# A change to a kernel

A Trainium2 kernel in raw Bass. Each change is traced through the code before it is run; then its result is given, and at the end why.

## The inputs

From the reference program:

~~~python
kernel_name = 'mk_macaron_d1_jaxref_r4_d4a4eb'
~~~

The reference program's inputs, by name, type and shape:

~~~text
L0_attn_x: float32 [2, 2048, 256]
L0_attn_norm_w: float32 [256]
L0_attn_W_in: float32 [1024, 256]
L0_attn_conv_w: float32 [512, 1, 4]
L0_attn_conv_b: float32 [512]
L0_attn_W_dt: float32 [512, 512]
L0_attn_b_dt: float32 [512]
L0_attn_W_B: float32 [16, 512]
L0_attn_W_C: float32 [16, 512]
L0_attn_A_log: float32 [512, 16]
L0_attn_D_param: float32 [512]
L0_attn_W_out: float32 [256, 512]
L0_attn_residual_scale: float32 []
L0_ffn_w1: float32 [1024, 256]
L0_ffn_b1: float32 [1024]
L0_ffn_w2: float32 [256, 1024]
L0_ffn_b2: float32 [256]
~~~

## The kernel

This version passes the check below. Parts that the changes do not touch are left out, as marked.

~~~python
import math
from collections import namedtuple
from contextlib import ExitStack
import concourse.bass as bass
from concourse import mybir
F32 = mybir.dt.float32
F32R = mybir.dt.float32r
ALU = mybir.AluOpType
ACT = mybir.ActivationFunctionType
AX = mybir.AxisListType
P = 128
B, L, D = 2, 2048, 256
E = 512
N = 16
H = 1024
TAPS = 4
KD, KE, KH = D // P, E // P, H // P
TT = 256
TILES = L // TT
G = B * TT // P
COLS = B * TT
S = 10
W = S + 1
ROWS = KE * B * N
CB = 12
CT = CB * S
BLOCKS = -(-L // S)
# ... lines 28 to 30 left out
A_HALF = 5.0
DTA_HALF = 8.0
SHARP = 0.5
# ... lines 34 to 40 stand in the diff
    own, first, second = areas
    RING, GF, XT = 4, 4, 3
    LAST = TILES - 1
    psT, psR, psD = banks[:, 0:2], banks[:, 2:6], banks[:, 6:8]
    psN = psT.rearrange("p k (h d) -> p (k h) d", d=D)
# ... lines 46 to 65 left out
    bcs = second.put("bcs", [2 * N, COLS])
# ... lines 67 to 81 left out
        sem(n) for n in ("raw1_in", "raw2_in", "w1n_in", "w2n_in", "b_in", "p_in", "padded"))
    filled, consts, set_up, pad_zero, halo_done = (
        sem(n) for n in ("filled", "consts", "set_up", "pad_zero", "halo_done"))
    signs, sums, means = (sem(n) for n in ("signs", "sums", "means"))
    xn_ready, t1_done, hi_ready, lo_ready = (sem(n) for n in ("xn_ready", "t1_done", "hi_ready", "lo_ready"))
    ring_done, ring_read = sem("ring_done"), sem("ring_read")
# ... lines 88 to 92 left out
    th_ready, dt_ready, u_ready = sem("th_ready"), sem("dt_ready"), sem("u_ready")
    r_out, sg_out, bc_out, dt_out, u_out = (sem(n) for n in ("r_out", "sg_out", "bc_out", "dt_out", "u_out"))
    x_in = [sem(f"x_in{q}") for q in range(XT)]
    xc_out = [sem(f"xc_out{q}") for q in range(2)]
    order = [("up", i, m) for i in range(2) for m in range(KH)]
    for i in range(TILES):
# ... lines 99 to 109 stand in the diff
        return bass.ds(i * TT, TT)
    def store(sp, name, tile, done, i):
        sp.dma_start(dram[name][:, :, steps(i)],
                     tile.rearrange("p a (b t) -> p (a b) t", b=B)).then_inc(done, 16)
    def store_dt_u(sp, i):
        sp.wait_ge(dt_ready, i + 1)
# ... lines 116 to 121 stand in the diff
            dve.wait_ge(dt_out, 16 * i)
        dve.tensor_scalar(dt[:], v[:], DT_HALF / SHARP, DT_MID, ALU.mult, ALU.add).then_inc(dt_ready, 1)
        dve.wait_ge(dt_ready, i + 1)
        if i >= 1:
            dve.wait_ge(u_out, 16 * i)
        dve.tensor_tensor(u[:], dt[:], xc[:, i % 2], ALU.mult).then_inc(u_ready, 1)
    def sync(sp, scan, post):
# ... lines 129 to 142 left out
            sp.dma_start(dram["bc"][:, :, steps(i)],
                         bcs[:].rearrange("p (b t) -> p b t", b=B)).then_inc(bc_out, 16)
# ... lines 145 to 152 left out
        for dst, src in ((win[:], dram["winT"].rearrange("(k p) m -> p k m", p=P)),
                         (convw[:], dram["convw"]), (convb[:], dram["convb"]),
                         (normw[:], dram["normw"]), (bdt[:], dram["bdt"]),
                         (wdt[:], dram["wdtT"].rearrange("(k p) m -> p k m", p=P)),
                         (wbc[:], dram["wbcT"].rearrange("(k p) m -> p k m", p=P))):
# ... lines 158 to 162 left out
        sp.dma_start(dram["dt"][:, :, L:LP], zero).then_inc(padded, 16)
        sp.dma_start(dram["u"][:, :, L:LP], zero).then_inc(padded, 16)
        sp.dma_start(dram["bc"][:, :, L:LP], zero[0:2 * N, 0:B, :]).then_inc(padded, 16)
        for b in range(B):
            sp.dma_start(dram["ub"][b, L:L + S].rearrange("t v x -> (t v) x"),
                         pad[0:S * SPLITS].rearrange("p a c -> p (a c)")[:, 0:ROW]).then_inc(padded, 16)
        store_r(0)
        for i in range(TILES):
            if i + XT < TILES:
                load_x(i + XT, 0, 1)
            if i >= 1:
                store_bc(i - 1)
# ... lines 175 to 180 stand in the diff
            store(sp, "sg", sg[:], sg_out, i)
            if i >= 1:
                store_dt_u(sp, i - 1)
            if i == 4:
                scan.load_piece(sp, 0)
            if i < LAST:
# ... lines 187 to 192 stand in the diff
                scan.load_first(sp)
        store_bc(LAST)
    def gpsimd(pool, scan):
        pool.memset(w.ident[:], 0.0).then_inc(filled, 1)
        pool.memset(w.mhalf[:], -0.5).then_inc(filled, 1)
        pool.wait_ge(filled, 2)
        pool.affine_select(out=w.ident[:], in_=w.ident[:], compare_op=ALU.not_equal, fill=1.0,
# ... lines 200 to 205 left out
        def norm2(i):
# ... lines 207 to 218 left out
            pool.tensor_tensor(s2[:], ln2.mv[:, :, 0], ln2.rs[:], ALU.mult).then_inc(ln2_steps, 1)
            pool.wait_ge(ln2_steps, 2 * i + 2)
            for k in range(G):
                pool.tensor_scalar(r[:, k, :], x1[:, k, :], s1[:, k:k + 1], s2[:, k:k + 1],
                                   ALU.mult, ALU.subtract).then_inc(r_ready, 1)
        rstd1(0)
        rstd1(1)
        norm2(0)
        for i in range(TILES):
            if i + 2 < TILES:
# ... lines 229 to 236 stand in the diff
            if n >= RING:
                pe.wait_ge(ring_read, n - RING + 1)
            return psR[:, n % RING, :]
        def turn_xn(i):
            pe.wait_ge(xn_ready, G * (i + 1))
            for k in range(KD):
                for q in range(G):
                    mm = pe.transpose(psT[:, k, q * P:(q + 1) * P], xn[:, q, k * P:(k + 1) * P], w.ident[:])
                mm.then_inc(t1_done, 1)
        def up(i):
            pe.wait_ge(hi_ready, KD * (i + 1))
            pe.wait_ge(lo_ready, KD * (i + 1))
            for m in range(KH):
                out = fill(("up", i, m))
                for k in range(KD):
                    for half in range(2):
                        mm = pe.matmul(out, w.s1[:, k, m * P:(m + 1) * P], xT[:, half, k, :],
                                       start=(k == 0 and half == 0), stop=(k == KD - 1 and half == 1))
                mm.then_inc(ring_done, 1)
        def down(i):
# ... lines 257 to 260 left out
            for d in range(KD):
                for k in range(KH):
                    if d == 0:
                        pe.wait_ge(split_lo, KH * i + k + 1)
                    for half in range(2):
                        mm = pe.matmul(psD[:, d, :], w.s2[:, k, d * P:(d + 1) * P], g[:, half, k, :],
                                       start=(k == 0 and half == 0), stop=(k == KH - 1 and half == 1))
                mm.then_inc(dn_done, 1)
        def turn_y(i):
# ... lines 270 to 272 left out
            for q in range(G):
                for d in range(KD):
                    mm = pe.transpose(psN[:, q, d * P:(d + 1) * P], yT[:, d, q * P:(q + 1) * P], w.ident[:])
            mm.then_inc(t2_done, 1)
        def turn_zn(i):
            pe.wait_ge(zn_ready, G * (i + 1))
            pe.wait_ge(x1_ready, i + 1)
            for k in range(KD):
                for q in range(G):
                    mm = pe.transpose(psT[:, k, q * P:(q + 1) * P], zn[:, q, k * P:(k + 1) * P], w.ident[:])
                mm.then_inc(t3_done, 1)
        def project(i, kind, m0):
            for m in range(KE):
                out = fill((kind, i, m))
                for k in range(KD):
                    mm = pe.matmul(out, win[:, k, (m0 + m) * P:(m0 + m + 1) * P], zT[:, k, :],
                                   start=(k == 0), stop=(k == KD - 1))
                mm.then_inc(ring_done, 1)
        def project_dt(i, m0, m1):
            for m in range(m0, m1):
                out = fill(("dt", i, m))
                for k in range(KE):
                    mm = pe.matmul(out, wdt[:, k, m * P:(m + 1) * P], xc[:, i % 2, k, :],
                                   start=(k == 0), stop=(k == KE - 1))
                mm.then_inc(ring_done, 1)
        def project_bc(i):
            out = fill(("bc", i, 0))
            for k in range(KE):
# ... lines 301 to 306 stand in the diff
        up(0)
        turn_xn(1)
        pe.wait_ge(signs, 2)
# ... lines 310 to 313 left out
        for i in range(TILES):
            turn_zn(i)
            if i >= 1:
# ... lines 317 to 322 stand in the diff
                turn_xn(i + 2)
            project(i, "gate", KE)
            if i < LAST:
                down(i + 1)
            pe.wait_ge(xc_ready, 2 * (i + 1))
            project_dt(i, 0, 1)
            if i < LAST:
# ... lines 330 to 337 stand in the diff
            act.wait_ge(ring_done, n + 1)
            return psR[:, n % RING, :]
        def high_x(i):
            for k in range(KD):
                act.wait_ge(t1_done, KD * i + k + 1)
                act.activation(xT[:, 0, k, :], psT[:, k, :], ACT.Copy).then_inc(hi_ready, 1)
        def gelus(i, m0, m1):
            for m in range(m0, m1):
                src = held(("up", i, m))
                if i * KH + m >= GF:
                    act.wait_ge(split_lo, i * KH + m - GF + 1)
                act.activation(gf[:, m % GF, :], src, ACT.Gelu, bias=w.b1[:, m:m + 1],
                               scale=w.a1[:, m:m + 1]).then_inc(ring_read, 1)
# ... lines 351 to 361 left out
        def copy_x(i, m0, m1):
            act.wait_ge(halo_done, i + 1)
            for m in range(m0, m1):
                src = held(("x", i, m))
# ... lines 366 to 375 left out
        def silu_gate(i):
            if i >= 1:
                act.wait_ge(sg_out, 16 * i)
            for m in range(KE):
                src = held(("gate", i, m))
                act.activation(sg[:, m, :], src, ACT.Silu).then_inc(ring_read, 1)
        def softplus(i, m0, m1):
            if i >= 1:
                act.wait_ge(dt_ready, i)
            for m in range(m0, m1):
                src = held(("dt", i, m))
                act.activation(v[:, m, :], src, ACT.Softplus, bias=bdt[:, m:m + 1]).then_inc(ring_read, 1)
        def tanh_v(i):
            act.wait_ge(ring_read, use["dt", i, KE - 1] + 1)
            act.activation(v[:], v[:], ACT.Tanh, scale=SHARP / (DT_HALF + 1e-8),
                           bias=dtbias[:]).then_inc(th_ready, 1)
        def copy_bc(i):
            src = held(("bc", i, 0))
            if i == LAST:
# ... lines 395 to 401 stand in the diff
        act.dma_start(w1n[:, 4:8], dram["w1"][H // 2:H].rearrange("(m p) k -> p m k", p=P)).then_inc(w1n_in, 16)
        act.wait_ge(raw1_in, 32)
# ... lines 404 to 418 left out
        for i in range(TILES):
            copy_z(i)
# ... lines 421 to 431 stand in the diff
                copy_x(i, 1, 2)
                scan.tanhs(act, 0, 16, 18)
# ... lines 434 to 439 stand in the diff
            if i + 2 < TILES:
                high_x(i + 2)
            silu_xc(i)
            silu_gate(i)
            if i < LAST:
# ... lines 445 to 447 left out
            if i < LAST:
# ... lines 449 to 452 left out
            if i < LAST - 1:
                softplus(i, 0, KE)
            if i == LAST - 1:
                act.wait_ge(t2_done, TILES)
                act.wait_ge(x1_ready, TILES)
                scan.tanhs(act, 0, 0, 8)
                softplus(i, 0, KE)
        scan.tanhs(act, 0, 33, 52)
        scan.squares(act, 0)
        scan.squares(act, 1)
# ... lines 463 to 469 stand in the diff
            if i >= 1:
                dve.wait_ge(t1_done, KD * i)
            for k in range(G):
                dve.tensor_scalar(xn[:, k, :], xt[:, i % XT, k, :], ln1.mv[:, k, 0:1], ln1.rs[:, k:k + 1],
                                  ALU.subtract, ALU.mult).then_inc(xn_ready, 1)
# ... lines 475 to 512 left out
        def convolve(i):
# ... lines 514 to 516 left out
            for c0 in range(0, KE, 2):
                for tap in range(TAPS):
                    for c in (c0, c0 + 1):
# ... lines 520 to 524 left out
                        src = xbuf[:, c, :, tap:tap + TT]
# ... lines 526 to 554 left out
        dve.tensor_scalar(w.b2[:], w.b2[:], 0.5, None, ALU.mult).then_inc(means, 1)
# ... lines 556 to 562 left out
        for i in range(TILES):
            if i + 2 < TILES:
# ... lines 565 to 571 stand in the diff
            if i + 2 < TILES:
                low_x(i + 2)
            if i < LAST:
                residual(i + 1)
            if i >= 1:
# ... lines 577 to 587 stand in the diff
UNITS = NB * B
QB = 4
QUADS = -(-NB // QB)
CQ = CB // QB
NCH = KE * N
RING = 4
DB = 16
GR = NCH // DB
# ... lines 596 to 598 left out
DRING = 6
URING = 4
# ... lines 601 to 608 stand in the diff
    return FB if c == 0 else DB
# ... lines 610 to 625 stand in the diff
    ones = own.put("sc_ones", [P, P])
    sq = own.put("sc_sq", [P, B, NCH])
    ss = own.put("sc_ss", [P, B])
    qs = own.put("qs", [P, B])
    rc = own.put("rc", [P, B])
    u0 = own.put("u0", [P, KE * B, 2])
    b0 = own.put("b0", [P, B, N, 2])
    tb = first.put("tb", [P, DB, DB, B, GR, S])
    decay = second.put("decay", [P, DRING, NCH * W])
    h = second.put("h", [P, 2, B, NCH, W])
    hc = second.put("hc", [P, 2, ROWS, QB * S])
    assert second.offset <= pre.dt_place
# ... lines 638 to 645 stand in the diff
    bc_in = [sem(f"bc_in{q}") for q in range(RING)]
# ... lines 647 to 654 stand in the diff
    y_out = [sem(f"y_out{q}") for q in range(2)]
    def inp(m):
        return psI[m % B].rearrange("p (r e) -> p r e", e=W)
    HR = NCH // 2
    def state(m):
        return h[:, (m // B) % 2, m % B]
    def tanh_rows(c, r):
        k, i = r // GR, r % GR
        held = tb[:, 0:blocks_of(c), k] if c % 2 == 0 else tb[:, k, 0:blocks_of(c)]
        return held[:, :, :, i, :]
# ... lines 665 to 667 left out
    def tile_of(t):
        return min(t // TT, TILES - 1)
    def relayout(sp, c):
        sp.wait_ge(pre.bc_out, 16 * (tile_of((c + 1) * CT) + 1))
        for b in range(B):
            sp.dma_start(
                dram["blk"][c * CB:(c + 1) * CB, b, :, :].rearrange("k n t -> n k t"),
                dram["bc"][N:2 * N, b, c * CT:(c + 1) * CT].rearrange("n (k t) -> n k t", t=S)
# ... lines 676 to 689 stand in the diff
                     dram["ub"][b, j * S + 1:(j + 1) * S + 1].rearrange("t v x -> (t v) x")
                     ).then_inc(ub_in[m % URING], 16)
    def load_first(sp):
# ... lines 693 to 697 left out
        for b in range(B):
            sp.dma_start(b0[:, b], dram["bc"][0:N, b:b + 1, 0:2].rearrange("n b t -> b n t")
                         .broadcast_to([P, N, 2])).then_inc(s_in, 16)
# ... lines 701 to 704 left out
    def load_units(sp):
        sp.wait_ge(ub_zero, URING)
        for m in range(URING):
# ... lines 708 to 755 stand in the diff
        n = P // S * S
        dve.tensor_reduce(residue[:], w.ident[:, 0:n].rearrange("p (k r) -> p r k", r=S), AX.X, ALU.add
                          ).then_inc(mask_steps, 1)
        dve.wait_ge(mask_steps, 1)
        dve.tensor_tensor(residue[:, 0:P - n], residue[:, 0:P - n], w.ident[:, n:P], ALU.add).then_inc(mask_steps, 1)
        dve.memset(mask[:], 0.0).then_inc(ub_zero, 1)
        dve.wait_ge(mask_steps, 2)
        dve.wait_ge(ub_zero, URING + 1)
        for g in range(S // 2):
            shift = (g * P - 1) % S
            dve.tensor_copy(mask[:, g, 1:1 + shift], residue[:, S - shift:S]).then_inc(mask_steps, 1)
            dve.tensor_copy(mask[:, g, 1 + shift:W], residue[:, 0:S - shift]).then_inc(mask_steps, 1)
    def sync(sp, pre, post):
        def store_y(c, quads):
            sp.wait_ge(y_copied, c * CQ + quads)
            sp.dma_start(dram["y"][:, :, c * CT:c * CT + quads * QB * S],
                         yc[:, c % 2, :, 0:quads * QB * S]).then_inc(y_out[c % 2], 16)
        after = {piece_unit(k) // 2: k for k in range(B, PIECES)}
        for j in range(NB):
            c, k = j // CB, j % CB
            dc, dk = chunk_of(j)
# ... lines 777 to 793 stand in the diff
                if j > 0:
                    sp.wait_ge(hc_ready, 2 * j * B)
                load_bc(sp, j + RING - 1)
            if k == QB + 2 and c > 0:
                store_y(c - 1, CQ)
            if dc == DCHUNKS - 1 and dk in (3, 5, 6, 8, 10, 11, 13, 14):
                sp.wait_ge(decay_ready, (j - 1) * B)
                post.fetch(sp, dk // 10, {3: "y", 5: "xc", 6: "sg", 8: "r", 10: "y", 11: "xc", 13: "sg", 14: "r"}[dk])
        last = (QUADS - 1) // CQ
        if (NB - 1) % CB < QB + 2:
            store_y(last - 1, CQ)
        store_y(last, QUADS - last * CQ)
    def gpsimd(pool):
# ... lines 807 to 813 left out
        def weigh(m, x):
            j, b = m // B, m % B
            pl, kh = j // QB, KE // 2
# ... lines 817 to 819 left out
            if b == 0 and x == 0 and j % QB == 0 and pl >= 2:
                pool.wait_ge(y_summed, pl - 1)
            pool.tensor_tensor(
                hc[:, pl % 2, x * kh * B * N:(x + 1) * kh * B * N, j % QB * S:(j % QB + 1) * S]
                .rearrange("p (c b n) e -> p c b n e", c=kh, b=B)[:, :, b],
# ... lines 825 to 831 stand in the diff
        pool.wait_ge(pre.sg_out, 16 * TILES)
        pool.wait_ge(pre.xc_out[0], 16 * TILES // 2)
        pool.wait_ge(pre.u_ready, TILES - 1)
        for m in range(UNITS):
            if B <= m + 1 < UNITS:
# ... lines 837 to 844 stand in the diff
            pe.wait_ge(sq_ready, m + 1)
            if m >= 1:
                pe.wait_ge(q_held, m)
            pe.matmul(psQ[:, b:b + 1], ones[:], ss[:, b:b + 1], start=True, stop=True).then_inc(sum_ready, 1)
        def inputs(m):
            pe.wait_ge(ub_in[m % URING], 16 * (m // URING + 1))
            for c in range(KE):
                if m >= B and c % (KE // 2) == 0:
                    pe.wait_ge(h_ready[c // (KE // 2)], m + 1)
                mm = pe.matmul(psI[m % B][:, c * N * W:(c + 1) * N * W], ub[m % URING][:, c * P:(c + 1) * P],
                               ub[m % URING][:, E:], start=True, stop=True)
            mm.then_inc(inp_ready, 1)
# ... lines 857 to 868 stand in the diff
        pieces = {piece_unit(k): k for k in range(B, PIECES)}
        each = N // (QB * B)
        pe.wait_ge(consts, 1)
        pe.wait_ge(pre.zT_ready, KD * TILES)
        pe.wait_ge(pre.yT_ready, KD * TILES)
        pe.wait_ge(ut_lo, B)
        inputs(0)
        inputs(1)
        pe.wait_ge(pre.ring_read, len(pre.order))
        for m in range(B):
            total(m)
# ... lines 880 to 897 stand in the diff
        act.wait_ge(a_in, 16)
        act.activation(a16[:], a16[:], ACT.Tanh, scale=SHARP / (A_HALF + 1e-8)).then_inc(a_steps, 1)
        act.wait_ge(a_steps, 1)
        act.activation(a16[:], a16[:], ACT.Exp, scale=A_HALF / SHARP).then_inc(a_steps, 1)
    def decay_scale(dve):
        dve.wait_ge(a_steps, 2)
        dve.tensor_scalar(a16[:], a16[:], -SHARP / (DTA_HALF + 1e-8), None, ALU.mult).then_inc(a_steps, 1)
    def tanhs(act, c, lo, hi):
        if lo == 0:
            act.wait_ge(dt_in[c % 2], 16 * (c // 2 + 1))
            if c == 0:
                act.wait_ge(a_steps, 3)
        for r in range(lo, hi):
            if c >= 1 and r // GR < blocks_of(c - 1):
                act.wait_ge(decay_ready, (first_of(c - 1) + r // GR + 1) * B)
            k = r // N
            act.activation(
                tanh_rows(c, r),
                dtc[:, c % 2, k * B:(k + 1) * B, 0:blocks_of(c) * S].rearrange("p b (k e) -> p k b e", e=S),
                ACT.Tanh, scale=a16[:, r:r + 1]).then_inc(tanh_done, 1)
    def squares(act, m):
# ... lines 919 to 925 left out
    def scalar(act, pre):
        def decays(m):
# ... lines 928 to 933 left out
            act.activation(
                decay[:, m % DRING].rearrange("p (g i e) -> p g i e", g=DB, e=W)[:, :, :, 1:],
                tanh_block(j, b), ACT.Exp, scale=DTA_HALF / SHARP).then_inc(decay_ready, 1)
        def copy_y(p):
# ... lines 938 to 949 stand in the diff
            if c + 1 >= DCHUNKS:
                return c + 1, []
            half = [k * GR + i for i in range(GR)][m % B * 2:m % B * 2 + 2]
            if k == blocks_of(c) - 1:
                half = [k * GR + i for i in range(GR)] if m % B == 0 else []
            if m == 0:
                half = list(range(GR)) + half
            spare = FB * GR + m - 1
            if c == 0 and FB * GR <= spare < NCH:
                half.append(spare)
            return c + 1, half
        pieces = {piece_unit(k): k for k in range(B, PIECES)}
        for m in range(AHEAD):
            decays(m)
        for m in range(UNITS):
            c, rows = rows_at(m)
            if m == 1:
                act.wait_ge(pre.r_out, 32 * TILES)
            if m + B < UNITS:
                squares(act, m + B)
            for r in rows:
# ... lines 971 to 980 stand in the diff
        def clamp(m):
            b = m % B
            dve.wait_ge(sum_ready, m + 1)
            dve.tensor_scalar(qs[:, b:b + 1], psQ[:, b:b + 1], 3.0e38, 1.0, ALU.min, ALU.max).then_inc(q_held, 1)
        def carry(m):
# ... lines 986 to 988 left out
            dve.tensor_scalar(inp(m)[:, :, 0], state(m - B)[:, :, S], rc[:, b:b + 1], None, ALU.mult
                              ).then_inc(carry_ready, 1)
        def scan(m, x):
# ... lines 992 to 996 left out
            half = slice(x * HR * W, (x + 1) * HR * W)
# ... lines 998 to 1005 left out
        for b in range(B):
            for x in range(2):
                kh = slice(x * KE // 2, (x + 1) * KE // 2)
                dve.tensor_tensor(
# ... lines 1010 to 1012 left out
                    b0[:, b, :, 0].unsqueeze(1).broadcast_to([P, KE // 2, N]),
                    ALU.mult).then_inc(h_ready[x], 1)
        dve.wait_ge(zeroed, 1)
        pre.dt_u(dve, TILES - 1)
        pieces = {piece_unit(k): k for k in range(B, PIECES)}
        clamp(0)
        clamp(1)
        for m in range(UNITS):
            carry(m)
            scan(m, 0)
# ... lines 1023 to 1038 stand in the diff
    own, first, second = areas
    GF, MID, LAST = 4, 6, TILES - 1
    psT, psX, psM, psD = banks[:, 0:2], banks[:, 2:4].rearrange("p k (h d) -> p (k h) d", d=D), banks[:, 4:6], banks[:, 6:8]
    dpar = own.put("dpar", [P, KE])
    rscale = own.put("rscale", [P, 1])
    ln = Rows(own, sem, "q_ln")
    ys, xc, sg, r = [], [], [], []
    for q in range(2):
        ys.append(first.put(f"q_ys{q}", [P, KE, COLS]))
        xc.append(first.put(f"q_xc{q}", [P, KE, COLS]))
# ... lines 1049 to 1065 left out
    stored = [sem(f"stored{q}") for q in range(2)]
    def steps(i):
        return bass.ds(i * TT, TT)
# ... lines 1069 to 1121 left out
    def project(pe, i, q, k0, k1):
# ... lines 1123 to 1128 left out
        for k in range(k0, k1):
            mm = pe.matmul(psX[:, q, :], ys[i % 2][:, k, q * P:(q + 1) * P], wout[:, k, :],
# ... lines 1131 to 1133 left out
    def tensor(pe):
        def turn_xn(i):
            pe.wait_ge(xn_ready, G * (i + 1))
            for k in range(KD):
                for q in range(G):
                    mm = pe.transpose(psT[:, k, q * P:(q + 1) * P], xn[:, q, k * P:(k + 1) * P], w.ident[:])
                mm.then_inc(t1_done, 1)
        def up(i, m0, m1):
            pe.wait_ge(hi_ready, KD * (i + 1))
            pe.wait_ge(lo_ready, KD * (i + 1))
            for m in range(m0, m1):
                if i * KH + m >= 2:
                    pe.wait_ge(gelu_done, i * KH + m - 1)
                for k in range(KD):
                    for half in range(2):
                        mm = pe.matmul(psM[:, m % 2, :], w.s1[:, k, m * P:(m + 1) * P], xT[:, half, k, :],
# ... lines 1150 to 1318 left out
    def put(self, name, shape, dtype=F32):
        place = self.part(-(-4 * math.prod(shape[1:]) // 32) * 32)
        return self.nc.alloc_sbuf_tensor_at(name, shape, dtype, offset=place)
# ... lines 1322 to 1333 left out
        self.ident = area.put("w_ident", [P, P])
# ... lines 1335 to 1349 left out
def build(nc, dram, out):
    def scratch(name, shape):
        return nc.dram_tensor(f"scratch_{name}", shape, F32, kind="Internal").ap()
    dram = dict(dram)
# ... lines 1354 to 1360 left out
    dram["ub"] = nc.dram_tensor("scratch_ub", (B, L + 2 * S, SPLITS, ROW), F32, kind="Internal").ap()
    dram["r"] = scratch("r", (B, L, D))
    with ExitStack() as ctx:
        def sem(name):
            return ctx.enter_context(nc.semaphore(name))
        start = -(-nc.sbuf_base // 64) * 64
        own = Area(nc, start, nc.sbuf_usable_end - start)
# ... lines 1368 to 1370 left out
        banks = ctx.enter_context(nc.psum_tensor("banks", [P, 8, COLS], F32))
        w = FfnWeights(own)
        pre = pre_stage(nc, dram, w, areas(), banks, sem)
        scan = scan_stage(nc, dram, w, areas(), banks, sem, pre)
# ... lines 1375 to 1402 left out
def kernel(L0_attn_x, L0_attn_norm_w, L0_attn_W_in, L0_attn_conv_w, L0_attn_conv_b, L0_attn_W_dt, L0_attn_b_dt,
# ... lines 1404 to 1424 left out
    arrays, dram = {}, {}
    for name, x in ins.items():
        x = np.ascontiguousarray(x)
        arrays[f"in_{name}"] = x
        dram[name] = nc.dram_tensor(f"in_{name}", x.shape, mybir.dt.from_np(x.dtype), kind="ExternalInput").ap()
# ... lines 1430 to 1433 left out
~~~

## The check

Each version is built for the chip and then run in the instruction-level simulator with its race detector on. The run must end, and the outputs must be finite and agree with the reference within bounds. A version can fail by a data race, a semaphore race, a deadlock, NaN or inf, wrong values, a read of memory that it has not written, or a refusal by the build. The simulator fills memory that was never written with NaN and refuses most reads of bytes that still belong to an earlier tile.

## Change 1, to the kernel above

~~~diff
--- before.py
+++ after.py
@@ -34,7 +34,7 @@
 CLAMP = 20.0
 FIRST = 80 * 1024
 SECOND = 88160
-Pre = namedtuple("Pre", """sync gpsimd tensor scalar vector dt_u store_dt_u order turn_of
+Pre = namedtuple("Pre", """sync gpsimd tensor scalar vector dt_u store_last stored order turn_of
     ring_done ring_read sg_out xc_out r_out u_out dt_out bc_out u_ready r_ready x1_ready t2_done t3_done conv_steps xc_ready
     zT_ready yT_ready dt_place""")
 def pre_stage(nc, dram, w, areas, banks, sem):
@@ -99,11 +99,13 @@
         if i >= 1:
             order.append(("bc", i - 1, 0))
         order += [("x", i, m) for m in range(KE)]
+        if i >= 1:
+            order.append(("bt", i - 1, 0))
         if 1 <= i < LAST:
             order += [("up", i + 1, m) for m in range(KH)]
         order += [("gate", i, m) for m in range(KE)]
         order += [("dt", i, m) for m in range(KE)]
-    order.append(("bc", TILES - 1, 0))
+    order += [("bc", TILES - 1, 0), ("bt", TILES - 1, 0)]
     use = {what: n for n, what in enumerate(order)}
     CONV = KE * TAPS
     def steps(i):
@@ -116,6 +118,14 @@
         store(sp, "dt", dt[:], dt_out, i)
         sp.wait_ge(u_ready, i + 1)
         store(sp, "u", u[:], u_out, i)
+    def store_last(sp, k):
+        name, tile, ready, done = ("dt", dt, dt_ready, dt_out) if k < KE else ("u", u, u_ready, u_out)
+        c = k % KE
+        sp.wait_ge(ready, LAST + 1)
+        sp.dma_start(dram[name][:, c * B:(c + 1) * B, steps(LAST)],
+                     tile[:, c, :].rearrange("p (b t) -> p b t", b=B)).then_inc(done, 16)
+    def stored(i):
+        return 16 * (i + 1) if i < LAST else 16 * (LAST + KE)
     def dt_u(dve, i):
         dve.wait_ge(th_ready, i + 1)
         if i >= 1:
@@ -175,6 +185,8 @@
             if i in (6, 7):
                 scan.load_piece(sp, i - 5)
                 scan.store_piece(sp, i - 6)
+            if i >= 2:
+                scan.store_b(sp, i - 2, 0, G)
             sp.wait_ge(xc_ready, 2 * (i + 1))
             store(sp, "xc", xc[:, i % 2], xc_out[i % 2], i)
             sp.wait_ge(ring_read, use["gate", i, KE - 1] + 1)
@@ -187,6 +199,7 @@
                 store_r(i + 1)
             else:
                 scan.load_units(sp)
+                scan.store_b(sp, LAST - 1, 0, G)
             if i == 3:
                 post.load_params(sp)
                 sp.wait_ge(padded, 80)
@@ -229,8 +242,8 @@
                 rstd1(i + 2)
             if i + 1 < TILES:
                 norm2(i + 1)
-            if i in (6, 7):
-                scan.mask_piece(pool, i - 6)
+            if i >= 1:
+                scan.spread_b(pool, i - 1, 0, G)
     def tensor(pe, scan):
         def fill(what):
             n = use[what]
@@ -301,6 +314,12 @@
                 mm = pe.matmul(out[0:2 * N, :], wbc[:, k, :], xc[:, i % 2, k, :],
                                start=(k == 0), stop=(k == KE - 1))
             mm.then_inc(ring_done, 1)
+        def turn_b(i):
+            out = fill(("bt", i, 0))
+            pe.wait_ge(ring_read, use["bc", i, 0] + 1)
+            for q in range(G):
+                mm = pe.transpose(out[:, q * N:(q + 1) * N], bcs[0:N, q * P:(q + 1) * P], w.ident[0:N, 0:N])
+            mm.then_inc(ring_done, 1)
         pe.wait_ge(consts, 1)
         turn_xn(0)
         pe.wait_ge(signs, 1)
@@ -317,6 +336,8 @@
                 project_bc(i - 1)
             pe.wait_ge(zT_ready, KD * (i + 1))
             project(i, "x", 0)
+            if i >= 1:
+                turn_b(i - 1)
             if 1 <= i < LAST:
                 up(i + 1)
             if i + 2 < TILES:
@@ -330,8 +351,9 @@
                 turn_y(i + 1)
             project_dt(i, 1, KE)
             if i in (5, 6):
-                scan.turn_piece(pe, i - 5, psD.rearrange("p k c -> p (k c)"))
+                scan.turn_piece(pe, i - 5, psD[:, 0], 0, KE)
         project_bc(LAST)
+        turn_b(LAST)
     def scalar(act, scan, post):
         def held(what):
             n = use[what]
@@ -395,7 +417,13 @@
                 act.wait_ge(ring_read, use["bc", i, 0])
             if i >= 1:
                 act.wait_ge(bc_out, 16 * i)
+                act.wait_ge(ring_done, use["bt", i - 1, 0] + 1)
             act.activation(bcs[:], src[0:2 * N, :], ACT.Copy).then_inc(ring_read, 1)
+        def copy_bt(i):
+            src = held(("bt", i, 0))
+            if i == LAST:
+                act.wait_ge(ring_read, use["bt", i, 0])
+            scan.copy_bt(act, i, src[:, 0:G * N], ring_read)
         act.dma_start(xt[:, 0, 2:4, :], dram["x"][1, steps(0), :].rearrange("(h p) d -> p h d", p=P)
                       ).then_inc(x_in[0], 16)
         act.dma_start(raw1[:, 1], dram["w1T"][P:2 * P]).then_inc(raw1_in, 16)
@@ -421,11 +449,13 @@
             if i == LAST:
                 scan.tanhs(act, 0, 8, 14)
             if i in (6, 7):
-                scan.high_piece(act, i - 6, psD.rearrange("p k c -> p (k c)"))
+                scan.high_piece(act, i - 6, psD[:, 0], 0, E)
             if i >= 1:
                 copy_bc(i - 1)
             if i < LAST:
                 copy_x(i, 0, KE)
+                if i >= 1:
+                    copy_bt(i - 1)
             else:
                 copy_x(i, 0, 1)
                 scan.tanhs(act, 0, 14, 16)
@@ -434,6 +464,7 @@
                 copy_x(i, 2, 3)
                 scan.tanhs(act, 0, 18, 20)
                 copy_x(i, 3, KE)
+                copy_bt(i - 1)
                 scan.tanhs(act, 0, 20, 33)
             if 1 <= i < LAST:
                 gelus(i + 1, 0, KH)
@@ -463,7 +494,9 @@
         softplus(LAST, 0, KE)
         tanh_v(LAST)
         copy_bc(LAST)
-        scan.tanhs(act, 0, 52, KE * N)
+        scan.tanhs(act, 0, 52, 54)
+        copy_bt(LAST)
+        scan.tanhs(act, 0, 54, KE * N)
     def vector(dve, scan, post):
         def apply1(i):
             dve.wait_ge(ln1.rstd_ready, i + 1)
@@ -565,7 +598,7 @@
                 stats1(i + 2)
                 apply1(i + 2)
             if i in (6, 7):
-                scan.low_piece(dve, i - 6, psD.rearrange("p k c -> p (k c)"))
+                scan.low_piece(dve, i - 6, psD[:, 0])
             convolve(i)
             if 1 <= i < LAST:
                 split_g(i + 1, 0, KH)
@@ -577,11 +610,12 @@
                 dt_u(dve, i - 1)
             if i < LAST:
                 apply2(i + 1)
+            if i == 0:
+                scan.masks(dve)
             if i == 4:
                 scan.decay_scale(dve)
-                scan.masks(dve)
                 post.residual_steps(dve)
-    return Pre(sync, gpsimd, tensor, scalar, vector, dt_u, store_dt_u, order, use,
+    return Pre(sync, gpsimd, tensor, scalar, vector, dt_u, store_last, stored, order, use,
                ring_done, ring_read, sg_out, xc_out, r_out, u_out, dt_out, bc_out, u_ready, r_ready, x1_ready, t2_done,
                t3_done, conv_steps, xc_ready, zT_ready, yT_ready, dt_place)
 NB = BLOCKS
@@ -601,8 +635,11 @@
 PIECES = B * L // P
 SPLITS = 4
 ROW = E + N * W
+LAST_EVEN = (UNITS - 6) // (QB * B) - 2
+assert LAST_EVEN % 2 == 0
 Scan = namedtuple("Scan", """sync gpsimd tensor scalar vector load_first load_units tanhs decay_rates decay_scale masks
-    decay_ready y_out y_copied squares load_piece turn_piece high_piece low_piece mask_piece store_piece ut_lo""")
+    decay_ready y_out y_copied squares load_piece turn_piece high_piece low_piece store_piece ut_lo
+    spread_b store_b copy_bt b_split""")
 def chunk_of(j):
     return (0, j) if j < FB else (1 + (j - FB) // DB, (j - FB) % DB)
 def blocks_of(c):
@@ -610,16 +647,21 @@
 def first_of(c):
     return 0 if c == 0 else FB + (c - 1) * DB
 def piece_unit(k):
-    return 12 * (k - B) + 2
+    return 10 * (k - B)
+def y_bank(p):
+    return 2 if p % B == 0 and p <= LAST_EVEN else 5
+def y_before(p):
+    return p - 2 if p <= LAST_EVEN + 1 else p - 1
 def scan_stage(nc, dram, w, areas, banks, sem, pre):
     own, first, second = areas
     dtc = own.put("dtc", [P, 2, KE * B, DB * S])
     bc = [own.put(f"bc{q}", [P, B, N, S]) for q in range(RING)]
     ub = [own.put(f"ub{q}", [P, ROW], F32R) for q in range(URING)]
     piece = own.put("piece", [P, KE, P])
-    piece_b = own.put("piece_b", [2 * N, P])
-    turned = own.put("turned", [P, 2, E + N], F32R)
-    spread = own.put("spread", [P, 2, N, W], F32R)
+    turned = own.put("turned", [P, 2, E], F32R)
+    bt = own.put("bt", [P, G, N])
+    bts = own.put("bts", [P, 2, G, N], F32R)
+    spread = own.put("spread", [P, 2, 2, N, W], F32R)
     residue = own.put("residue", [P, S])
     mask = own.put("mask", [P, S // 2, W])
     a16 = own.put("a16", [P, NCH])
@@ -638,8 +680,7 @@
     yc = second.put("yc", [P, 2, KE * B, CT])
     EDGE = COLS - 2 * N * W
     psI = [q.rearrange("p k c -> p (k c)")[:, EDGE:EDGE + NCH * W] for q in (banks[:, 0:2], banks[:, 6:8])]
-    psT = banks[:, 2:4].rearrange("p k c -> p (k c)")
-    psQ, psY = banks[:, 4], banks[:, 5]
+    psT, psQ = banks[:, 3], banks[:, 4]
     a_in, s_in, blk_out, consts = sem("a_in"), sem("s_in"), sem("blk_out"), sem("s_consts")
     dt_in = [sem(f"dt_in{q}") for q in range(2)]
     ub_in = [sem(f"ub_in{q}") for q in range(URING)]
@@ -647,8 +688,10 @@
     zeroed, a_steps, tanh_done, decay_ready = (sem(n) for n in ("s_zeroed", "a_steps", "tanh_done", "decay_ready"))
     inp_ready, carry_ready = sem("inp_ready"), sem("carry_ready")
     h_ready = [sem(f"h_ready{x}") for x in range(2)]
-    piece_in, ut_done, ut_hi, ut_lo, spread_done, ub_out = (
-        sem(n) for n in ("piece_in", "ut_done", "ut_hi", "ut_lo", "spread_done", "ub_out"))
+    piece_in, ut_done, ut_hi, ut_lo, ut_out = (
+        sem(n) for n in ("piece_in", "ut_done", "ut_hi", "ut_lo", "ut_out"))
+    b_split, spread_done = sem("b_split"), sem("spread_done")
+    b_out = [sem(f"b_out{q}") for q in range(2)]
     ub_zero, mask_steps = sem("ub_zero"), sem("mask_steps")
     sq_ready, sum_ready, q_held = (sem(n) for n in ("sq_ready", "sum_ready", "q_held"))
     norm_ready, hc_ready, y_summed, y_copied = (sem(n) for n in ("norm_ready", "hc_ready", "y_summed", "y_copied"))
@@ -676,14 +719,17 @@
             ).then_inc(blk_out, 16)
     def load_dt(sp, c):
         t0, n = first_of(c) * S + 1, blocks_of(c) * S
-        sp.wait_ge(pre.dt_out, 16 * (tile_of(t0 + n - 1) + 1))
+        sp.wait_ge(pre.dt_out, pre.stored(tile_of(t0 + n - 1)))
         sp.dma_start(dtc[:, c % 2, :, 0:n], dram["dt"][:, :, t0:t0 + n]).then_inc(dt_in[c % 2], 16)
     def load_bc(sp, j):
         sp.dma_start(bc[j % RING][:], dram["blk"][j:j + 1].rearrange("o b n t -> o (b n t)")
                      .broadcast_to([P, B * N * S])).then_inc(bc_in[j % RING], 16)
     def load_unit(sp, m):
         j, b = m // B, m % B
-        sp.wait_ge(ub_out, 64 * (B * (min((j + 1) * S, L - 1) // P) + b + 1))
+        t = min((j + 1) * S, L - 1)
+        sp.wait_ge(ut_out, 32 * (B * (t // P) + b + 1))
+        for q in range(2):
+            sp.wait_ge(b_out[q], 2 * 16 * (G // 2) * (t // TT + 1))
         if m >= URING:
             sp.wait_ge(inp_ready, m - URING + 1)
         sp.dma_start(ub[m % URING][0:SPLITS * S, :].bitcast(F32),
@@ -708,48 +754,63 @@
             load_unit(sp, m)
     def load_piece(sp, k):
         t, b = k // B * P, k % B
-        sp.wait_ge(pre.u_out, 16 * (t // TT + 1))
-        sp.wait_ge(pre.bc_out, 16 * (t // TT + 1))
+        sp.wait_ge(pre.u_out, pre.stored(t // TT))
         if k >= 1:
             sp.wait_ge(ut_done, k)
         sp.dma_start(piece[:], dram["u"].rearrange("p (c b) t -> p c b t", b=B)[:, :, b, t:t + P]).then_inc(piece_in, 16)
-        sp.dma_start(piece_b[:], dram["bc"][:, b, t:t + P]).then_inc(piece_in, 16)
-    def turn_piece(pe, k, out):
-        pe.wait_ge(piece_in, 32 * (k + 1))
-        if k >= 1:
-            pe.wait_ge(ut_lo, k)
-        for c in range(KE):
-            pe.transpose(out[:, c * P:(c + 1) * P], piece[:, c, :], w.ident[:])
-        pe.transpose(out[:, E:E + 2 * N], piece_b[:], w.ident[0:2 * N, 0:2 * N]).then_inc(ut_done, 1)
-    def high_piece(act, k, src):
-        act.wait_ge(ut_done, k + 1)
-        if k >= 1:
-            act.wait_ge(ub_out, 64 * k)
-            act.wait_ge(spread_done, k)
-        act.activation(turned[:, 0, :], src[:, 0:E + N], ACT.Copy).then_inc(ut_hi, 1)
+    def turn_piece(pe, k, out, c0, c1):
+        if c0 == 0:
+            pe.wait_ge(piece_in, 16 * (k + 1))
+            if k >= 1:
+                pe.wait_ge(ut_lo, k)
+        for c in range(c0, c1):
+            mm = pe.transpose(out[:, c * P:(c + 1) * P], piece[:, c, :], w.ident[:])
+        if c1 == KE:
+            mm.then_inc(ut_done, 1)
+    def high_piece(act, k, src, e0, e1):
+        if e0 == 0:
+            act.wait_ge(ut_done, k + 1)
+            if k >= 1:
+                act.wait_ge(ut_out, 32 * k)
+        act.activation(turned[:, 0, e0:e1], src[:, e0:e1], ACT.Copy).then_inc(ut_hi, 1)
     def low_piece(dve, k, src):
-        dve.wait_ge(ut_hi, k + 1)
-        dve.tensor_tensor(turned[:, 1, :], src[:, 0:E + N], turned[:, 0, :].bitcast(F32), ALU.subtract).then_inc(ut_lo, 1)
-    def mask_piece(pool, k):
-        pool.wait_ge(ut_lo, k + 1)
-        if k == 0:
-            pool.wait_ge(mask_steps, 2 + 2 * (S // 2))
-        if k >= 1:
-            pool.wait_ge(ub_out, 64 * k)
-        pool.tensor_tensor(
-            spread[:], turned[:, :, E:].bitcast(F32).unsqueeze(3).broadcast_to([P, 2, N, W]),
-            mask[:, k // B % (S // 2)].unsqueeze(1).unsqueeze(1).broadcast_to([P, 2, N, W]),
-            ALU.mult).then_inc(spread_done, 1)
+        dve.wait_ge(ut_hi, k + 1 if k < B else 2 * (k + 1) - B)
+        dve.tensor_tensor(turned[:, 1, :], src, turned[:, 0, :].bitcast(F32), ALU.subtract).then_inc(ut_lo, 1)
     def store_piece(sp, k):
         t, b = k // B * P, k % B
-        rows = dram["ub"][b, t:t + P].rearrange("t (r h) x -> t r h x", h=2)
         sp.wait_ge(ut_lo, k + 1)
         for r in range(2):
-            sp.dma_start(rows[:, r, :, 0:E], turned[:, :, 0:E].bitcast(F32)).then_inc(ub_out, 16)
-        sp.wait_ge(spread_done, k + 1)
-        for half in range(2):
-            sp.dma_start(rows[:, :, half, E:], spread[:].bitcast(F32).rearrange("p r n e -> p r (n e)")
-                         ).then_inc(ub_out, 16)
+            sp.dma_start(dram["ub"][b, t:t + P, 2 * r:2 * r + 2, 0:E], turned[:].bitcast(F32)).then_inc(ut_out, 16)
+    def copy_bt(act, i, src, read):
+        if i >= 1:
+            act.wait_ge(b_split, 2 * i)
+        act.activation(bt[:].rearrange("p q n -> p (q n)"), src, ACT.Copy).then_inc(read, 1)
+    def spread_b(pool, i, q0, q1):
+        if q0 == 0:
+            pool.wait_ge(pre.ring_read, pre.turn_of["bt", i, 0] + 1)
+            if i >= 1:
+                pool.wait_ge(spread_done, G * i)
+            pool.tensor_copy(bts[:, 0], bt[:]).then_inc(b_split, 1)
+            pool.wait_ge(b_split, 2 * i + 1)
+            pool.tensor_tensor(bts[:, 1], bt[:], bts[:, 0].bitcast(F32), ALU.subtract).then_inc(b_split, 1)
+            pool.wait_ge(b_split, 2 * i + 2)
+            if i == 0:
+                pool.wait_ge(mask_steps, 2 + 2 * (S // 2))
+        for q in range(q0, q1):
+            if G * i + q >= 2:
+                pool.wait_ge(b_out[q % 2], 2 * 16 * ((G * i + q) // 2))
+            pool.tensor_tensor(
+                spread[:, q % 2], bts[:, :, q].bitcast(F32).unsqueeze(3).broadcast_to([P, 2, N, W]),
+                mask[:, (i * TT // P + q % 2) % (S // 2)].unsqueeze(1).unsqueeze(1).broadcast_to([P, 2, N, W]),
+                ALU.mult).then_inc(spread_done, 1)
+    def store_b(sp, i, q0, q1):
+        for q in range(q0, q1):
+            t = i * TT + q % 2 * P
+            sp.wait_ge(spread_done, G * i + q + 1)
+            for half in range(2):
+                sp.dma_start(
+                    dram["ub"][q // 2, t:t + P].rearrange("t (r h) x -> t r h x", h=2)[:, :, half, E:],
+                    spread[:, q % 2].bitcast(F32).rearrange("p r n e -> p r (n e)")).then_inc(b_out[q % 2], 16)
     def masks(dve):
         for q in range(URING):
             dve.memset(ub[q][:].bitcast(F32), 0.0).then_inc(ub_zero, 1)
@@ -777,17 +838,19 @@
             if dk == 1 and dc + 2 < DCHUNKS:
                 sp.wait_ge(tanh_done, (dc + 1) * NCH)
                 load_dt(sp, dc + 2)
-            if j == 4:
-                pre.store_dt_u(sp, TILES - 1)
+            if 1 <= j <= 2 * KE:
+                pre.store_last(sp, j - 1)
+            if j in (6, 8, 10, 12):
+                store_b(sp, TILES - 1, j // 2 - 3, j // 2 - 2)
             if k == 1 and c + 2 < CHUNKS:
                 relayout(sp, c + 2)
+            if j - 4 in after:
+                store_piece(sp, after[j - 4])
             for m in ((j + 1) * B + URING - B, (j + 1) * B + URING - B + 1):
                 if m < UNITS:
                     load_unit(sp, m)
-            if j - 1 in after and after[j - 1] + 1 < PIECES:
-                load_piece(sp, after[j - 1] + 1)
-            if j - 2 in after:
-                store_piece(sp, after[j - 2])
+            if j - 3 in after and after[j - 3] + 1 < PIECES:
+                load_piece(sp, after[j - 3] + 1)
             if j + RING - 1 < NB:
                 if (j + RING - 1) % CB == 0:
                     sp.wait_ge(blk_out, ((j + RING - 1) // CB + 1) * 32)
@@ -825,7 +888,6 @@
                 state(m)[:, x * HR:(x + 1) * HR, 0:S].rearrange("p (c n) e -> p c n e", c=kh),
                 bc[j % RING][:, b].unsqueeze(1).broadcast_to([P, kh, N, S]),
                 ALU.mult).then_inc(hc_ready, 1)
-        pieces = {piece_unit(k): k for k in range(B, PIECES)}
         norm(0)
         norm(1)
         pool.wait_ge(pre.ring_read, len(pre.order))
@@ -837,8 +899,8 @@
                 norm(m + 1)
             weigh(m, 0)
             weigh(m, 1)
-            if m - 1 in pieces:
-                mask_piece(pool, pieces[m - 1])
+            if m in (8, 12, 16, 20):
+                spread_b(pool, TILES - 1, m // 4 - 2, m // 4 - 1)
     def tensor(pe, post):
         def total(m):
             b = m % B
@@ -857,12 +919,12 @@
         def readout(p, n0, n1):
             if n0 == 0:
                 pe.wait_ge(hc_ready, 2 * min((p + 1) * QB * B, UNITS))
-                if p >= 1:
-                    pe.wait_ge(y_copied, p)
+                if y_before(p) >= 0:
+                    pe.wait_ge(y_copied, y_before(p) + 1)
             wide = min(QB, NB - p * QB) * S
             for n in range(n0, n1):
                 rhs = hc[:, p % 2].rearrange("p (c n) t -> p c n t", n=N)[:, :, n, 0:wide]
-                mm = pe.matmul(psY[:, 0:KE * B * wide], w.ident[:], rhs,
+                mm = pe.matmul(banks[:, y_bank(p), 0:KE * B * wide], w.ident[:], rhs,
                                start=(n == 0), stop=(n == N - 1))
             if n1 == N:
                 mm.then_inc(y_summed, 1)
@@ -880,18 +942,21 @@
         for m in range(UNITS):
             if m + B < UNITS:
                 total(m + B)
-                inputs(m + B)
-            if m in pieces:
-                turn_piece(pe, pieces[m], psT)
             if m >= UNITS - 6:
                 q, k = (m - UNITS + 6) // 2, (m - UNITS + 6) % 2 * (KE // 2)
                 pe.wait_ge(ut_lo, PIECES)
+                pe.wait_ge(y_copied, LAST_EVEN + 1)
                 post.project(pe, 0, q, k, k + KE // 2)
             if m == UNITS - 1:
                 post.project(pe, 0, G - 1, 0, KE)
             p, part = m // (QB * B) - 1, m % (QB * B)
             if p >= 0:
                 readout(p, part * each, (part + 1) * each)
+            if m + B < UNITS:
+                inputs(m + B)
+            for c in range(KE):
+                if m - c in pieces:
+                    turn_piece(pe, pieces[m - c], psT, c, c + 1)
         for p in range(UNITS // (QB * B) - 1, QUADS):
             readout(p, UNITS % (QB * B) * each if p == UNITS // (QB * B) - 1 else 0, N)
     def decay_rates(act):
@@ -938,12 +1003,12 @@
             wide = min(QB, NB - p * QB) * S
             c, o = p // CQ, p % CQ * QB * S
             if p == 0:
-                act.wait_ge(pre.dt_out, 16 * TILES)
+                act.wait_ge(pre.dt_out, pre.stored(TILES - 1))
             if p % CQ == 0 and c >= 2:
                 act.wait_ge(y_out[c % 2], 16 * (c // 2))
             act.wait_ge(y_summed, p + 1)
             act.activation(yc[:, c % 2, :, o:o + wide],
-                           psY[:, 0:KE * B * wide].rearrange("p (c t) -> p c t", t=wide),
+                           banks[:, y_bank(p), 0:KE * B * wide].rearrange("p (c t) -> p c t", t=wide),
                            ACT.Copy).then_inc(y_copied, 1)
         def rows_at(m):
             c, k = chunk_of((m + AHEAD - B) // B)
@@ -971,10 +1036,11 @@
                 tanhs(act, c, r, r + 1)
             if m + AHEAD < UNITS:
                 decays(m + AHEAD)
-            if m % (QB * B) == 0 and m >= 2 * QB * B:
+            if m % (QB * B) == 1 and m >= 2 * QB * B:
                 copy_y(m // (QB * B) - 2)
-            if m in pieces:
-                high_piece(act, pieces[m], psT)
+            for x in range(2):
+                if m - KE - x in pieces:
+                    high_piece(act, pieces[m - KE - x], psT, x * E // 2, (x + 1) * E // 2)
         for p in range((UNITS - 1) // (QB * B) - 1, QUADS):
             copy_y(p)
     def vector(dve, pre, post):
@@ -1023,16 +1089,16 @@
             if B <= m + 1 < UNITS:
                 clamp(m + 1)
             scan(m, 1)
-            if m - 1 in pieces:
-                low_piece(dve, pieces[m - 1], psT)
+            if m - KE - 2 in pieces:
+                low_piece(dve, pieces[m - KE - 2], psT)
             k = UNITS - m
             if k in (18, 16, 14, 12):
                 post.skip(dve, 0, (18 - k) // 2)
             if k in (11, 10, 9, 8):
                 post.gate(dve, 0, 11 - k)
     return Scan(sync, gpsimd, tensor, scalar, vector, load_first, load_units, tanhs, decay_rates, decay_scale, masks,
-                decay_ready, y_out, y_copied, squares, load_piece, turn_piece, high_piece, low_piece, mask_piece,
-                store_piece, ut_lo)
+                decay_ready, y_out, y_copied, squares, load_piece, turn_piece, high_piece, low_piece,
+                store_piece, ut_lo, spread_b, store_b, copy_bt, b_split)
 Post = namedtuple("Post", """sync gpsimd tensor scalar vector load_params fetch project residual_scale residual_steps
     skip gate""")
 def post_stage(nc, dram, out, w, areas, banks, sem, pre, scan):
~~~

### Trace

1. Diff in order.
- `Pre`: `store_dt_u` is replaced by `store_last`, `stored`.
- `order`: a `("bt", i-1, 0)` ring turn after x; bc, bt at the end.
- `store_last`, `stored`: the last dt/u tile goes out as four DMAs each.
- SP: `store_b`. Pool: `spread_b` replaces `mask_piece`. PE: `turn_b`, four 16-row transposes of `bcs` into a ring bank. ACT: `copy_bt` into `bt`.
- Pre pieces use `psD[:, 0]`, bank 6. `masks` moves from i=4 to i=0.
- Scan: `piece_unit` = 10(k-2); y alternates banks 2 and 5; `psT` is bank 3; new `bt`, `bts`, `spread` pairs, `ut_out`, `b_out`, `b_split`.
- Piece turns, highs and lows are spread over several units; `inputs` follows `readout`; `copy_y` runs one unit later.

2. Does the ring order match on both sides? Tile i: bc(i-1), four x, bt(i-1), up(i+1), gate, dt. PE runs `project_bc`, `project(x)`, `turn_b`, `up`, gate, dt. ACT runs `copy_bc`, `copy_x`, `copy_bt`, `gelus`, `silu_gate`, `softplus`. At LAST `copy_bt` comes after all x copies and before gate, and the tail is bc then bt. With bc at n0, bt is n0+5; `fill` waits for ring_read n0+2, which already includes the explicit `use["bc"]+1` = n0+1. The counts agree.

3. Is `bcs` safe? `turn_b` waits for the ACT write. The next `copy_bc` waits for `ring_done, use["bt", i - 1, 0] + 1`, so the PE read comes first. Shapes: [16,128] with a 16x16 identity gives [128,16]; q=0,1 are batch 0 and q=2,3 batch 1, as `store_b` uses with `q // 2` and `q % 2`. Rows 0:N are the B rows that `b0` also takes.
After the last tile, scan buffers in `second` may cover `bcs`. ACT has waited for that bt's ring_done, and Pool's main loop waits for `len(pre.order)`, which now counts bt. Lines 807-813, 998-1005 and 1010-1012, which may write `second` earlier, are left out, as is the offset of `bcs`.

4. `bt`, `bts`, `spread`. `copy_bt` waits for b_split 2i, so both Pool reads of the previous tile are done. `bts` is rewritten after spread_done 4i. Both Pool dependencies through SBUF carry a wait.
Slot q%2: entry n = 4i+q waits for 32*(n//2). For n=2: 32, store n=0 complete; for n=30: 480, fifteen stores on slot 0. Each store is two DMAs of 16. No later store can fill an earlier count, because its spread waited for the full earlier one. `load_unit` asks 64*(tile+1), which is two entries per tile per slot.

5. Can Pool and SP lock each other? Pool at i holds in `spread_b(i-1)` q=2 until SP at i+1 issues `store_b(i-1)`. SP first runs `store_bc(i)`, which needs ACT `copy_bc(i)`, PE `turn_zn(i+1)`, and DVE `apply2(i+1)` in its trip i. That needs Pool's `norm2(i+1)`, issued before the spread in the same trip; `rstd1(i+2)` is also earlier. At i=5, SP's trip 6 also needs `store_piece(0)`: DVE `low_piece(0)` comes before `convolve(6)`, and ACT `high_piece(0)` before `copy_bc(5)`; neither needs Pool's trip 6. At the end SP stores tile 6 after `load_units`, which needs only pieces 0, 1, B tile 0 and ub_zero. No cycle appears.

6. Last B tile: Pool spreads q=0..3 at m=8,12,16,20; SP stores at j=6,8,10,12. Pool at m=16 needs the j=6 store, which needs the m=8 spread. This progresses. Its readers, near j=177, are far off.

7. Pieces. k=2 turns at PE m=0..3, highs at ACT m=4,5, low at DVE m=6, store at SP j=4. ut_hi is 2 after the pre pieces, then two each: k=2 waits for 4, k=31 for 62; the formula 2(k+1)-B gives these. `turned` is rewritten only after ut_out 32k; bank 3 is rewritten only after ut_lo k. `load_piece(k+1)` at j=5(k-2)+3 waits for ut_done, met at PE m=2j-3.
Supply: a unit needs block q when 10(j+3) >= 128q, and piece 2q+1 stores at j=10q-1. For q=1 that is j=10 against 9; for q=15 it is j=189 against 149. `store_piece` also precedes `load_unit` in a trip. DVE at pu+6 waits for ACT pu+5, whose squares and decays must not need a later scan. The shift keeps the former one-unit distance, although `AHEAD` and lines 919-933 are hidden.

8. y banks. LAST_EVEN = (410-6)//8-2 = 48. p=0 uses bank 2, p=1 bank 5, p=2 bank 2 after y_copied 1; p=48 uses bank 2 after 47 copies; p=49 bank 5 after 48; p=50 bank 5 after 50; p=51 after 51. `copy_y(p)` runs at ACT m=8p+17, the sum ends at PE m=8p+15. p=49 is copied at m=409 and the tail takes 50, 51. PE's readout(50) at m=408 waits for that copy, and ACT waits for nothing from PE after 407.
`post.project` writes banks 2 and 3 from m=404: it waits for y_copied 49 (ACT m=401) and ut_lo 32. Thus the open group of p=50 is in bank 5, away from these start flags.

9. Does `inputs` after `readout` stall? At m=8p+8 the readout needs hc of unit m-1, whose inputs were issued at PE m-3. Pool's weigh there needs no later PE trip. It is slower at worst.

10. `store_last`: dt at j=1..4, u at j=5..8. dt_out ends at 112+64 = 176 = `stored(7)`; earlier tiles ask at most 112, and the DVE writer of tile 7 waited for 112. SP at j=1 waits for dt_ready 8, produced by `pre.dt_u(dve, TILES - 1)` before the scan loop and with no need of SP's later trips.
Is yc over dt guarded? copy_y(0) waits for 176. Could yc also touch u, now stored later? decay 16896 + h 11264 + hc 40960 = 69120; yc ends at 76800. The assert puts dt at or past 69120, so its 8192 bytes reach at least 77312; yc stays at or before dt's end. Neither version has copy_y wait for u_out, so only dt can be meant there; the place of u is left out.

11. `masks` at i=0 reads `w.ident`. By then DVE has passed `t1_done` or hi_ready waits, and PE's transposes came after `consts`, so the ident writes come first. `load_units` still waits for ub_zero. `mask_steps` 12 is waited for by Pool once at tile 0, which DVE reaches without Pool's help.

12. Operands: the Pool instructions touch only SBUF; `low_piece` has one PSUM input; 512 columns fill one bank exactly. Mask index (2i + q%2) % 5 equals t//128 % 5. Space in `own`: -512 -128 +1408 +256 +512 = +1536 bytes; the total cannot be formed from the printed lines.

13. Weighing: no printed line fails. The riskiest new access is PE's late read of `bcs` against later writers; `act.wait_ge(ring_done, use["bt", i - 1, 0] + 1)` closes it per tile, and the bt turn in `len(pre.order)` mostly closes it at the end. The remaining doubt is in hidden aliases and the space total. The forecast is a pass.

Verdict before the run: it passes the check (chance of passing: 75 in 100).

### Result

The version passed the check. It also gave the right result on a Trainium2 chip.

## Why change 1 passed

A near version failed with a semaphore race:

~~~text
SemaphoreRace: Pool (I-3001) waits for semaphore $186 b_out >= 32, which can be met by SP (I-219) (incremented it to 16), SP (I-220) (incremented it to 32) and also by SP (I-222) (incremented it to 48), SP (I-223) (incremented it to 64): on hardware the wait may pass after either.
~~~

From that version to this one (the hunks that bear on the fault; 11 others are left out):

~~~diff
--- before.py
+++ after.py
@@ -691,5 +691,6 @@
     piece_in, ut_done, ut_hi, ut_lo, ut_out = (
         sem(n) for n in ("piece_in", "ut_done", "ut_hi", "ut_lo", "ut_out"))
-    b_split, spread_done, b_out = (sem(n) for n in ("b_split", "spread_done", "b_out"))
+    b_split, spread_done = sem("b_split"), sem("spread_done")
+    b_out = [sem(f"b_out{q}") for q in range(2)]
     ub_zero, mask_steps = sem("ub_zero"), sem("mask_steps")
     sq_ready, sum_ready, q_held = (sem(n) for n in ("sq_ready", "sum_ready", "q_held"))
@@ -728,5 +729,6 @@
         t = min((j + 1) * S, L - 1)
         sp.wait_ge(ut_out, 32 * (B * (t // P) + b + 1))
-        sp.wait_ge(b_out, 2 * G * 16 * (t // TT + 1))
+        for q in range(2):
+            sp.wait_ge(b_out[q], 2 * 16 * (G // 2) * (t // TT + 1))
         if m >= URING:
             sp.wait_ge(inp_ready, m - URING + 1)
@@ -794,11 +799,11 @@
         for q in range(q0, q1):
             if G * i + q >= 2:
-                pool.wait_ge(b_out, 2 * 16 * (G * i + q - 1))
+                pool.wait_ge(b_out[q % 2], 2 * 16 * ((G * i + q) // 2))
             pool.tensor_tensor(
                 spread[:, q % 2], bts[:, :, q].bitcast(F32).unsqueeze(3).broadcast_to([P, 2, N, W]),
                 mask[:, (i * TT // P + q % 2) % (S // 2)].unsqueeze(1).unsqueeze(1).broadcast_to([P, 2, N, W]),
                 ALU.mult).then_inc(spread_done, 1)
-    def store_b(sp, i):
-        for q in range(G):
+    def store_b(sp, i, q0, q1):
+        for q in range(q0, q1):
             t = i * TT + q % 2 * P
             sp.wait_ge(spread_done, G * i + q + 1)
@@ -806,5 +811,5 @@
                 sp.dma_start(
                     dram["ub"][q // 2, t:t + P].rearrange("t (r h) x -> t r h x", h=2)[:, :, half, E:],
-                    spread[:, q % 2].bitcast(F32).rearrange("p r n e -> p r (n e)")).then_inc(b_out, 16)
+                    spread[:, q % 2].bitcast(F32).rearrange("p r n e -> p r (n e)")).then_inc(b_out[q % 2], 16)
     def masks(dve):
         for q in range(URING):
~~~

The change could most easily have broken at the reuse of the two `spread` slots. The near version put every B store on one `b_out`. For entry n = 2 Pool waited for `2 * 16 * (G * i + q - 1)` = 32, the value that the two DMAs of entry 0 add. Entry 1's two DMAs can be in flight beside them and add to the same count. The message names just that: a wait for 32 met by SP I-219 and I-220 (16, 32) or by I-222 and I-223 (48, 64). That these are entries 0 and 1 is likely, read from the values. Pool could then overwrite slot 0 while entry 0's store still read it.

The passing version keeps one count per slot: `b_out[q % 2]`, waited to `2 * 16 * ((G * i + q) // 2)`. The next store on a slot waits on `spread_done` of a spread that itself waited for the slot's full count, so no later increment can stand in. `load_unit` waits on both counts.

The rule is in the message and in the Trainium skill's DMA page: partial increments from up to 16 engines mix when two DMAs in flight share a semaphore, so a wait that counts only one in-flight slot's DMAs can be met by another's too, which that slot's own semaphore prevents.

The trace in hindsight. Step 4 decided it: it counted 32 for n = 2 and 480 for n = 30 and saw that no later store can fill an earlier count.

Step 11 is false in "which DVE reaches without Pool's help": `masks` reads `w.ident`, which Pool fills. That work stands earlier in Pool's program, so no cycle follows.

Step 8 names only "the open group of p=50". At m = 404 to 407 `m // (QB * B) - 1` gives 49, and 50 follows at 408. Both use bank 5.

Step 2's "bt is n0+5" holds for tiles 0 to 6 only. At the tail bt comes right after bc, at n0+1, so `fill` waits only for n0-2, and there the explicit wait for `use["bc", i, 0] + 1` is the one that guards the read of `bcs`.

Steps 3, 7, 10 and 12 left doubts on left-out lines: writers over `bcs`, `AHEAD`, the place of `u`, the space total. The build settles the space; the simulator and chip runs showed no fault from the others.

To carry over. When a change stores double-buffered slots by DMA, check, for a wait which frees one slot, that every increment of its semaphore which it does not count is ordered after that wait or after the increments it counts.
